# A change to a kernel

A Trainium2 kernel in Tile. Each change is traced through the code before it is run; then its result is given, and at the end why.

## The inputs

From the reference program:

~~~python
kernel_name = 'mk_hybrid_d1_jaxref_r8_52f1ac'
~~~

The reference program's inputs, by name, type and shape:

~~~text
L0_attn_a_x: float32 [1, 2048, 256]
L0_attn_a_Wq: float32 [256, 256]
L0_attn_a_bq: float32 [256]
L0_attn_a_Wk: float32 [64, 256]
L0_attn_a_bk: float32 [64]
L0_attn_a_Wv: float32 [64, 256]
L0_attn_a_bv: float32 [64]
L0_attn_a_Wo: float32 [256, 256]
L0_attn_a_bo: float32 [256]
L0_attn_b_Wq: float32 [256, 256]
L0_attn_b_Wk: float32 [256, 256]
L0_attn_b_Wv: float32 [256, 256]
L0_attn_b_Wo: float32 [256, 256]
L0_ffn_gate_W_packed: int32 [2048, 128]
L0_ffn_gate_scales: float32 [2048, 8]
L0_ffn_up_W_packed: int32 [2048, 128]
L0_ffn_up_scales: float32 [2048, 8]
L0_ffn_down_W_packed: int32 [256, 1024]
L0_ffn_down_scales: float32 [256, 64]
~~~

## The kernel

This version passes the check below. Parts that the changes do not touch are left out, as marked.

~~~python
from contextlib import ExitStack
from itertools import zip_longest
import concourse.bass as bass
import concourse.tile as tile
from concourse import mybir
from concourse._compat import with_exitstack
from concourse.masks import make_identity
F32 = mybir.dt.float32
F32R = mybir.dt.float32r
BF16 = mybir.dt.bfloat16
U8 = mybir.dt.uint8
U32 = mybir.dt.uint32
I32 = mybir.dt.int32
FP8 = mybir.dt.float8e4
AF = mybir.ActivationFunctionType
ALU = mybir.AluOpType
AX = mybir.AxisListType
PSUM = bass.MemoryType.PSUM
P = 128
S = 2048
D = 256
NH = 16
HD = 16
NKV = 4
NG = NH // 4
MLP = 2048
NFC = MLP // P
TB = 512
NB = S // TB
NT = TB // P
EPS = 1e-5
NEG = -(2.0 ** 127)
QK_SCALE = HD ** -0.5
GELU_A = 0.044715
GELU_C = 0.7978845608028654
VW = HD + 1
V_PAD = 32 - VW
def weave(main, side, rest=0):
    done = 0
    for n, step in enumerate(main):
        first, *second = step if isinstance(step, tuple) else (step,)
        first()
        want = min(len(side), -(-(n + 1) * len(side) // max(1, len(main) - rest)))
        while done < want:
            side[done]()
            done += 1
        for f in second:
            f()
    while done < len(side):
        side[done]()
        done += 1
def blend(a, b):
    keyed = [((n + 0.5) / len(a), 0, n, f) for n, f in enumerate(a)]
    keyed += [((n + 0.5) / len(b), 1, n, f) for n, f in enumerate(b)]
    return [f for *_, f in sorted(keyed, key=lambda k: k[:3])]
def cut(steps, n):
    while 0 < n < len(steps) and getattr(steps[n - 1], "open", False):
        n += 1
    return steps[:n], steps[n:]
def holding(f):
    f.open = True
    return f
# ... lines 63 to 88 left out
):
# ... lines 90 to 96 left out
    const = ctx.enter_context(tc.tile_pool(name="const", bufs=1))
    small = ctx.enter_context(tc.tile_pool(name="small", bufs=2))
    pre = ctx.enter_context(tc.tile_pool(name="pre", bufs=1))
    psum = ctx.enter_context(tc.tile_pool(name="psum", bufs=1, space=PSUM))
    dram = ctx.enter_context(tc.tile_pool(name="dram", bufs=1, space=bass.MemoryType.DRAM))
    def ps_s():
        return psum.tile([P, 2, 512], F32, tag="s", name="ps_s", bufs=3)
    def ps_av():
        return psum.tile([P, 512], F32, tag="av", name="ps_av")
    def ps_m():
        return psum.tile([P, 512], F32, tag="m", name="ps_m")
    xt = [const.tile([P, NT, D], F32, tag=f"x{b}", name=f"x{b}") for b in range(NB)]
    def load_x(b, part=slice(0, NT)):
        own = x[b * TB : (b + 1) * TB, :].rearrange("(t p) d -> p t d", p=P)
        nc.sync.dma_start(out=xt[b][:, part], in_=own[:, part])
    def load_w(parts, tag, pool, by):
        width = sum(w.shape[1] for w in parts)
        t = pool.tile([P, 2, width], F32, tag=tag, name=tag)
        at = 0
        for w in parts:
            n = w.shape[1]
            by.dma_start(
                out=t[:, :, at : at + n], in_=w.rearrange("(c p) n -> p c n", p=P)
            )
            at += n
        return t
    first_w = ctx.enter_context(ExitStack())
    once = first_w.enter_context(tc.tile_pool(name="once", bufs=1))
    cos_t = once.tile([P, S // P, HD], F32, tag="cos", name="cos_t")
    sin_t = once.tile([P, S // P, HD], F32, tag="sin", name="sin_t")
    def load_angles(part):
        for t, src in ((cos_t, rope_cos), (sin_t, rope_sin)):
            nc.sync.dma_start(
                out=t[:, part, :], in_=src.rearrange("(t p) d -> p t d", p=P)[:, part]
            )
# ... lines 132 to 134 left out
    bqkv = once.tile([P, D + 2 * 64], F32, tag="bqkv", name="bqkv")
    for src, at in ((bq, 0), (bk, D), (bv, D + 64)):
        n = src.shape[1]
        nc.sync.dma_start(out=bqkv[:, at : at + n], in_=src.broadcast_to([P, n]))
    wqkv_a = load_w([wq_a, wk_a, wv_a], "wqkv_a", once, nc.scalar)
    bo_t = once.tile([P, D], F32, tag="bo", name="bo_t")
    nc.scalar.dma_start(out=bo_t, in_=bo.broadcast_to([P, D]))
    for b in range(1, NB):
        load_x(b)
    load_angles(slice(NT, S // P))
    wo_first = load_w([wo_a], "wo", pre, nc.sync)
    wqkv_second = load_w([wq_b, wk_b, wv_b], "wqkv_b", const, nc.sync)
    neg_half = const.tile([P, NT], F32, tag="neg_half", name="neg_half")
    nc.gpsimd.memset(neg_half, -0.5)
    ident = const.tile([P, P], F32, tag="ident", name="ident")
    make_identity(nc, ident)
    ident_b = const.tile([P, P], BF16, tag="ident_b", name="ident_b")
    nc.vector.tensor_copy(ident_b, ident)
    mask_w = const.tile([P, 2, 2, P], BF16, tag="mask_w", name="mask_w")
    mask_t = const.tile([P, 2, 2, P // 2], BF16, tag="mask_t", name="mask_t")
    nothing = const.tile([P, TB], BF16, tag="nothing", name="nothing")
    nc.vector.memset(nothing, 0.0)
    sel = const.tile([P, 2, P], BF16, tag="sel", name="sel")
    m_pad = const.tile([P, NT, 2, 64], BF16, tag="m_pad", name="m_pad")
    nrot = D + 64
    w_swap = once.tile([P, 2, nrot], F32, tag="w_swap", name="w_swap")
    b_swap = once.tile([P, nrot], F32, tag="b_swap", name="b_swap")
    bias = once.tile([P, 3, 2], F32, tag="bias", name="bias")
    def swapped_columns():
        for dst, src in (
            (b_swap.unsqueeze(1), bqkv[:, :nrot].unsqueeze(1)), (w_swap, wqkv_a[:, :, :nrot])
        ):
            for to, of in ((0, 1), (1, 0)):
                nc.gpsimd.tensor_copy(
                    dst.rearrange("p c (f two) -> p c f two", two=2)[:, :, :, to],
                    src.rearrange("p c (f two) -> p c f two", two=2)[:, :, :, of],
                )
    def turned_biases():
        pt = ps_av()
        for c in range(3):
            n = min(P, nrot - c * P)
            for k, src in ((0, bqkv), (1, b_swap)):
                nc.tensor.matmul(
                    pt[:n, 2 * c + k : 2 * c + k + 1], lhsT=src[0:1, c * P : c * P + n],
                    rhs=ident[0:1, 0:1], start=True, stop=True,
                )
        nc.vector.tensor_copy(bias[:, :2], pt[:, :4].rearrange("p (c k) -> p c k", k=2))
        nc.vector.tensor_copy(bias[:64, 2], pt[:64, 4:6])
    def masks(pool):
        w_f = pool.tile([64, 2, 2, P], F32, tag="w_f", name="w_f")
        t_f = pool.tile([64, 2, 2, P // 2], F32, tag="t_f", name="t_f")
        nc.gpsimd.memset(w_f, 0.0)
        nc.gpsimd.memset(t_f, 0.0)
        def put(to, fill, compare, base, step, row=1):
            nc.gpsimd.affine_select(
                out=to, in_=to, pattern=[[step, to.shape[1]]], compare_op=compare, fill=fill,
                base=base, channel_multiplier=row,
            )
        def triangles():
            for kind, alone in ((0, 63), (1, 0)):
                for part in range(2):
                    put(t_f[:, kind, part, :], NEG, ALU.is_ge, 0, *((-1,) if kind == 0 else (1, -1)))
                part = 1 - kind
                put(t_f[:, kind, part, :], NEG, ALU.not_equal, -alone, 0)
                if kind == 0:
                    put(w_f[:, 0, 0, :64], 1.0, ALU.not_equal, 0, -1)
                    put(w_f[:, 0, 1, 64:127], 1.0, ALU.not_equal, 0, -1)
                    put(w_f[:, 0, 1, :64], 1.0, ALU.not_equal, -alone, 0)
                else:
                    put(w_f[:, 1, 1, 64:], 1.0, ALU.not_equal, 0, -1)
                    put(w_f[:, 1, 0, 1:64], 1.0, ALU.not_equal, -1, -1)
                    put(w_f[:, 1, 0, 64:], 1.0, ALU.not_equal, -alone, 0)
        def both_halves():
            for to, of in ((mask_w, w_f), (mask_t, t_f)):
                nc.vector.tensor_copy(to[:64], of)
                nc.sync.dma_start(out=to[64:], in_=to[:64])
        def picks():
            sel_f = pool.tile([P, 2, P], F32, tag="sel_f", name="sel_f")
            nc.gpsimd.memset(sel_f, 0.0)
            for p in range(2):
                for r in range(2):
                    for h in range(3):
                        nc.gpsimd.affine_select(
                            out=sel_f[:, p, :], in_=sel_f[:, p, :], pattern=[[0, P]],
                            compare_op=ALU.not_equal, fill=1.0, base=-(64 * r + 3 * p + h),
                            channel_multiplier=1,
                        )
            nc.gpsimd.tensor_copy(sel, sel_f)
            nc.gpsimd.memset(m_pad, 0.0)
        return triangles, both_halves, picks
    wg = const.tile([P, 2, MLP], F32, tag="wg", name="wg")
    wu = const.tile([P, 2, MLP], F32, tag="wu", name="wu")
    wd_kept = dram.tile([P, NFC, D], F32, tag="wd_kept", name="wd_kept")
    def layernorm_steps(xb, held):
        def one(i):
            if i == 0:
                held["sums"] = small.tile([P, NT, 6], F32, tag="stats", name="stats")
                held["mv"] = small.tile([P, NT, 2], F32, tag="mv", name="mv")
            nc.vector.bn_stats(held["sums"][:, i, :], xb[:, i, :])
            nc.vector.bn_aggr(held["mv"][:, i, :], held["sums"][:, i, :])
        def root():
            ve = small.tile([P, NT], F32, tag="ve", name="ve")
            nc.vector.tensor_scalar(ve, held["mv"][:, :, 1], EPS, None, ALU.add)
            rstd = small.tile([P, NT], F32, tag="rstd", name="rstd")
            nc.gpsimd.tensor_tensor(rstd, ve, neg_half, ALU.pow)
            held["stats"] = (held["mv"], rstd)
        return [lambda i=i: one(i) for i in range(NT)] + [root]
    def normed(xb, i, stats):
        mv, rstd = stats
        xn = small.tile([P, D], F32, tag="xn", name="xn", bufs=4)
        nc.vector.tensor_scalar(
            xn, xb[:, i, :], mv[:, i, 0:1], rstd[:, i : i + 1], ALU.subtract, ALU.mult
        )
        return xn
    def new_xnT():
        return pre.tile([P, 2, TB], F32, tag="xnT", name="xnT", bufs=2)
    def dequant_steps(pool):
        def unpack(src, scale, results, done):
# ... lines 253 to 255 left out
            def load():
                q = pool.tile([P, TB], I32, tag="dq_q", name="dq_q", bufs=2)
                nc.sync.dma_start(out=q, in_=src) if len(src.shape) == 2 else nc.sync.dma_start(
                    out=q.rearrange("p (c h) -> p c h", h=D), in_=src
                )
                s = pool.tile([P, TB], F32, tag="dq_s", name="dq_s", bufs=2)
                for r in range(8):
                    rows = s[16 * r : 16 * (r + 1), :]
                    row = scale(r)
                    if len(row.shape) == 3:
                        rows = rows.rearrange("p (c h) -> p c h", h=D)
                    nc.gpsimd.dma_start(out=rows, in_=row.broadcast_to(list(rows.shape)))
                held["q"], held["s"] = q, s
            def lowest():
                b8 = pool.tile([P, TB], U8, tag="dq_b", name="dq_b")
                nc.gpsimd.tensor_copy(
                    b8, held["q"].bitcast(U8).rearrange("p (n k) -> p n k", k=4)[:, :, 0]
                )
                held["w"] = b8.bitcast(U32)
            def move(k):
                w = held["w"]
                t = pool.tile([P, n], U32, tag=f"dq_t{k}", name="dq_t")
                v = pool.tile([P, n], U32, tag=f"dq_v{k}", name="dq_v")
# ... lines 279 to 284 left out
                e = pool.tile([P, n], U32, tag=f"dq_e{k}", name="dq_e")
                nc.vector.tensor_tensor(e, t, v, ALU.bitwise_or)
                held[k] = e
            def scaled(k):
                to = results()[k]
                code, sc = held[k].bitcast(FP8), held["s"]
                if len(to.shape) == 3:
                    code = code.rearrange("p (c h) -> p c h", h=D)
                    sc = sc.rearrange("p (c h) -> p c h", h=D)
                nc.vector.scalar_tensor_tensor(to, code, 64.0, sc, ALU.mult, ALU.mult)
                if k == 1 and done:
                    done()
# ... lines 297 to 309 left out
        for k in range(4):
            cc = slice(2 * k, 2 * k + 2)
            held = {}
            def results(held=held):
                if not held:
                    held["t"] = pool.tile([P, 4, D], F32, tag="dq_d", name="dq_d")
                w = held["t"].rearrange("p (c b) h -> p b c h", b=2)
                return w[:, 0], w[:, 1]
            def done(held=held, k=k):
                nc.sync.dma_start(out=wd_kept[:, 4 * k : 4 * k + 4, :], in_=held["t"])
# ... lines 320 to 322 left out
        steps = pieces[0][:1]
# ... lines 324 to 326 left out
    class Attention:
        def __init__(self, first, wqkv):
            self.first, self.wqkv = first, wqkv
            self.kvh = NKV if first else NH
            self.npair = NKV if first else NH // 2
            self.krows = self.kvh * HD
            self.kT, self.vv, self.qT, self.mT, self.att = {}, {}, {}, {}, {}
            self.q_d, self.k_d = {}, {}
            self.owed, self.after = [], []
        def place(self, pool, b):
            kvh = self.kvh
            self.kT[b] = pool.tile([P, self.npair, TB], F32R, tag=f"kT{b}", name=f"kT{b}")
            v_b = pool.tile([P, NT, kvh * VW + V_PAD], F32, tag=f"v{b}", name=f"v{b}")
            nc.gpsimd.memset(v_b[:, :, kvh * VW :], 0.0)
            ones = v_b[:, :, : kvh * VW].rearrange("p t (h c) -> p t h c", c=VW)
            nc.gpsimd.memset(ones[:, :, :, HD : HD + 1], 1.0)
            self.vv[b] = v_b
        def prep_steps(self, b, alone=False, load=False, picks=None, amid=(), fill=None):
            first, wqkv, krows = self.first, self.wqkv, self.krows
            xb = xt[b]
            held = {}
            def norm(i):
                held["xn", i] = normed(xb, i, held["stats"])
            def add_bias():
                for i in range(NT):
                    nc.gpsimd.tensor_tensor(xb[:, i, :], xb[:, i, :], bo_t, ALU.add)
            def turn_x(n):
# ... lines 354 to 359 left out
                else:
                    pt = ps_m()
                for c in range(2):
                    for i in range(2):
                        nc.tensor.transpose(
                            pt[:, (2 * c + i) * P : (2 * c + i + 1) * P],
                            held["xn", 2 * n + i][:, c * P : (c + 1) * P], ident,
                        )
                nc.scalar.copy(
                    held["xnT"][:, :, 2 * n * P : 2 * (n + 1) * P],
                    pt.rearrange("p (c t) -> p c t", c=2),
                )
            def copies(k):
                if k == 0:
                    held["turns"] = self.wk.tile([P, 2, TB], F32, tag="turns", name="turns", bufs=1)
                table = (cos_t, sin_t)[k][:, b * NT : (b + 1) * NT, :]
                rep = self.wk.tile([P, NT, P // HD, HD], F32, tag="rep", name="rep")
                nc.gpsimd.tensor_copy(
                    rep, table.unsqueeze(2).broadcast_to([P, NT, P // HD, HD])
                )
                held["rep", k] = rep
            def turn_angles(k):
                if k == 0 and alone:
                    held["angles"] = ps_s()
                pt = held["angles"][:, k, :] if alone else ps_m()
                for i in range(NT):
                    nc.tensor.transpose(
                        pt[:, i * P : (i + 1) * P],
                        held["rep", k][:, i].rearrange("p h d -> p (h d)"), ident,
                    )
                nc.scalar.copy(held["turns"][:, k, :], pt)
            def project(pt, w, c, n):
                for kc in range(2):
                    nc.tensor.matmul(
                        pt[:n], lhsT=w[:, kc, c * P : c * P + n], rhs=held["xnT"][:, kc, :],
                        start=(kc == 0), stop=(kc == 1),
                    )
            def room(c, swapped):
                return ps_s()[:, 0, :] if alone else ps_m()
            def straight(c, n):
                pt = room(c, 0)
                project(pt, wqkv, c, n)
                plain, r = [
                    self.wk.tile([P, TB], F32, tag=f"r{k}", name="r", bufs=1 + k) for k in range(2)
                ]
                other = self.wk.tile([P, TB], F32, tag="r2", name="r", bufs=2)
                nc.scalar.activation(plain[:n], pt[:n], AF.Identity, bias=bias[:n, c, 0:1])
                for to, of in ((0, 1), (1, 0)):
                    nc.sync.dma_start(
                        out=other[:n].rearrange("(f two) t -> two f t", two=2)[to],
                        in_=plain[:n].rearrange("(f two) t -> two f t", two=2)[of],
                    )
                nc.vector.scalar_tensor_tensor(
                    r[:n], pt[:n], bias[:n, c, 0:1], held["turns"][:n, 0, :], ALU.add, ALU.mult,
                )
                held["straight", c] = r, other
            def rotated(c, n):
                r, other = held["straight", c]
                nc.vector.tensor_tensor(other[:n], other[:n], held["turns"][:n, 1, :], ALU.mult)
                nc.gpsimd.tensor_tensor(r[:n], r[:n], other[:n], ALU.add)
                held["of", c] = r
            def of_chunk(f, c):
                def step():
                    held["of"] = held["of", c]
                    f(c, krows if c == 2 else P)
                return step
            def pair(c, n):
                pt = held["pair", c] = ps_s()
                project(pt[:, 0, :], wqkv, c, n)
                project(pt[:, 1, :], w_swap, c, n)
            def rotated_pair(c, n):
                pt = held["pair", c]
                for swapped in range(2):
                    r = self.wk.tile([P, TB], F32, tag=f"r{swapped}", name="r", bufs=1 + swapped)
                    nc.vector.scalar_tensor_tensor(
                        r[:n], pt[:n, swapped, :], bias[:n, c, swapped : swapped + 1],
                        held["turns"][:n, swapped, :], ALU.add, ALU.mult,
                    )
                    held["r", swapped] = r
                r = self.wk.tile([P, TB], F32, tag="sum", name="sum", bufs=2)
                nc.vector.tensor_tensor(
                    r[:n], held["r", 0][:n], held["r", 1][:n], ALU.add
                )
                held["of"] = r
            def plain(c, n):
                held["of"] = room(c, 0)
                project(held["of"], wqkv, c, n)
            def high(c, n):
                h = pre.tile([P, TB], F32R, tag="high", name="high", bufs=2)
                nc.scalar.copy(h[:n], held["of"][:n])
                held["high"] = h
            def low(c, n):
                to = dram.tile([2, n, TB], F32, tag=f"h{first}{b}{c}", name="h")
                h = held["high"]
                lo = pre.tile([P, TB], F32R, tag="low", name="low", bufs=2)
                nc.sync.dma_start(out=to[0], in_=h[:n].bitcast(F32))
                nc.vector.tensor_tensor(
                    lo[:n], held["of"][:n], h[:n].bitcast(F32), ALU.subtract
                )
                nc.sync.dma_start(out=to[1], in_=lo[:n].bitcast(F32))
                held["halves", c] = (h, lo)
                (self.q_d if c < 2 else self.k_d)[b, c] = to
            def choices():
                nc.gpsimd.memset(picks.bitcast(F32), 0.0)
                for half in range(2):
                    for p in range(2):
                        to = picks[:, p, half].rearrange("k (r h c d) -> k r h c d", r=2, h=2, d=HD)
                        of = ident[:, 2 * HD * p : 2 * HD * (p + 1)]
                        nc.gpsimd.tensor_copy(
                            to[:, :, half],
                            of.rearrange("k (r d) -> k r d", d=HD).unsqueeze(2).broadcast_to(
                                [P, 2, 2, HD]
                            ),
                        )
                    to = picks[:64, 2, half].rearrange("k (r c h d) -> k r c h d", r=2, h=2, d=HD)
                    nc.gpsimd.tensor_copy(
                        to[:, :, :, half],
                        ident[:64, :HD].unsqueeze(1).unsqueeze(1).broadcast_to([64, 2, 2, HD]),
                    )
            def set_keys(c, n):
                pt = ps_s()[:, 0, :]
                for half in range(2):
                    nc.tensor.matmul(
                        pt, lhsT=picks[:n, 2, half], rhs=held["halves", c][half][:n],
                        start=(half == 0), stop=(half == 1),
                    )
                nc.scalar.copy(self.kT[b][:, 0, :], pt)
            def set_queries():
                to = self.qpool.tile([P, 2, TB], F32R, tag="qT", name="qT", bufs=3)
                pt = ps_s()
                for p in range(2):
                    for half in range(2):
                        nc.tensor.matmul(
                            pt[:, p, :], lhsT=picks[:, p, half], rhs=held["halves", 0][half],
                            start=(half == 0), stop=(half == 1),
                        )
                nc.scalar.copy(to[:, 0], pt[:, 0])
                nc.vector.tensor_copy(to[:, 1], pt[:, 1])
                self.qT[b, 0] = to
            def value(n):
                if alone and (n == 0 or not first):
                    held["value"] = ps_av() if first else ps_s()[:, 0, :]
                pt = held["value"] = held["value"] if alone else ps_m()
                at = 2 * krows * n if alone and first else 0
                for i in range(2):
                    to = pt[:, at + i * krows : at + (i + 1) * krows]
                    t = (2 * n + i) * P
                    for c in range(2):
                        nc.tensor.matmul(
                            to, lhsT=held["xnT"][:, c, t : t + P],
                            rhs=wqkv[:, c, D + krows : D + 2 * krows],
                            start=(c == 0), stop=(c == 1),
                        )
            def keep_value(n):
                at = 2 * krows * n if alone and first else 0
                to = self.vv[b][:, 2 * n : 2 * n + 2, : self.kvh * VW].rearrange(
                    "p t (h c) -> p t h c", c=VW
                )[:, :, :, :HD]
                of = held["value"][:, at : at + 2 * krows].rearrange(
                    "p (t h d) -> p t h d", t=2, d=HD
                )
                if first:
                    bias_v = bqkv[:, D + krows :].rearrange("p (h d) -> p h d", d=HD)
                    for i in range(2):
                        nc.vector.tensor_tensor(to[:, i], of[:, i], bias_v, ALU.add)
                else:
                    nc.scalar.copy(to, of)
            def values():
                for n in range(2):
                    value(n)
                    keep_value(n)
            steps = layernorm_steps(xb, held)
            steps += [lambda k=k: copies(k) for k in range(2)] if first else []
            steps += [lambda i=i: norm(i) for i in range(NT)]
            steps += [add_bias] if first and not alone else []
            if first:
                steps.append(lambda: turn_angles(0))
                steps += [lambda: fill(4)] if picks else []
                steps.append(lambda: turn_angles(1))
            steps += [lambda: turn_x(0), lambda: turn_x(1)]
            steps.insert(len(steps) - 1, turned_biases) if first and alone else None
            if first and not alone:
                keep = lambda n: (value(n), keep_value(n))
                of = lambda f, c: lambda: f(c, krows if c == 2 else P)
                steps += [of(straight, 0), lambda: keep(0), of(rotated, 0), of(straight, 2)]
                steps += [of_chunk(high, 0), of_chunk(low, 0), of(rotated, 2), of(straight, 1)]
                steps += [of_chunk(high, 2), of_chunk(low, 2), of(rotated, 1), lambda: keep(1)]
                steps += [of_chunk(high, 1), of_chunk(low, 1), lambda: self.load_k(b, 2)]
                return steps
            steps += [choices] if picks else []
            if picks:
                of = lambda f, c: lambda: f(c, krows if c == 2 else P)
                steps.append(lambda: fill(3))
                steps += [of(f, c) for c in (2, 0) for f in (pair, rotated_pair, high, low)]
                steps += [of(pair, 1), lambda: set_keys(2, krows), lambda: fill(2), set_queries]
                steps.append(lambda: fill(3))
                steps += [lambda: self.load_k(b, 2, 1), lambda: self.load_q(b, 1)]
                for step, idle in zip(amid, (0, 0, 1, 1, 2, 2, 2, 0, 1)):
                    steps += [step, lambda idle=idle: fill(idle)]
                steps[-1:-1] = [lambda: value(0), lambda: value(1)]
                self.after = [lambda: keep_value(0), lambda: keep_value(1)]
                self.after += [of(f, 1) for f in (rotated_pair, high, low)]
                self.after += [lambda: self.load_q(b, 2), add_bias]
                return steps
            else:
                kc = [*range(2, (D + krows + P - 1) // P)]
                for c in [*kc, 0, 1] if alone else [0, *kc, 1]:
                    n = min(P, D + krows - c * P)
                    if c == 1 and alone:
                        steps.append(values)
                    steps.append(holding(lambda c=c, n=n: plain(c, n)))
                    steps += [holding(lambda c=c, n=n: high(c, n)), lambda c=c, n=n: low(c, n)]
                    if c >= 2:
                        steps.append(lambda c=c: self.load_k(b, c))
                    elif c == 0 and load:
                        steps += [lambda g=g: self.load_q(b, g) for g in range(2)]
            if not alone:
                for n in range(2):
                    steps.append(lambda n=n: (value(n), keep_value(n)))
            return steps
        def load_k(self, b, c, done=0):
            p0 = 4 * (c - 2)
            for r in range(2):
                for half in range(2):
                    of = self.k_d[b, c][half]
                    if self.first:
                        src = of.rearrange("(h d) t -> d h t", d=HD)
                    else:
                        src = of.rearrange("(h r d) t -> r d h t", r=2, d=HD)[r]
                    for copy in range(2):
                        row = 64 * r + 32 * copy + 16 * half
                        nc.gpsimd.dma_start(
                            out=self.kT[b][row : row + HD, p0 + done : p0 + 4, :].bitcast(F32),
                            in_=src[:, done:],
                        )
        def load_q(self, b, g):
            to = self.qpool.tile([P, 2, TB], F32R, tag="qT", name="qT", bufs=3)
            rows = slice(64 * (g % 2), 64 * (g % 2) + 64)
            for half in range(2):
                src = self.q_d[b, g // 2][half, rows].rearrange("(h r d) t -> r d h t", r=2, d=HD)
                for r in range(2):
                    for copy in range(2):
                        row = 64 * r + 32 * half + 16 * copy
                        nc.sync.dma_start(out=to[row : row + HD].bitcast(F32), in_=src[r])
            self.qT[b, g] = to
        def key_rows(self, c, g, p, r, at):
            return self.kT[c][64 * r : 64 * r + 64, g if self.first else 2 * g + p, at]
        @staticmethod
        def add_mask(pt, kind, at):
            for part in range(2):
                to = slice(at + 64 * part, at + 64 * part + 64)
                for r in range(2):
                    rows = slice(64 * r, 64 * r + 64)
                    nc.tensor.matmul(
                        pt[:, r, to], lhsT=mask_w[rows, kind, part, :],
                        rhs=mask_t[rows, kind, part, :], start=False, stop=(part == 1),
                    )
        def settle(self, kind=None):
            due = [f for k, f in self.owed if kind in (None, k)]
            if due:
                due, self.owed = self.owed, []
                for _, f in due:
                    f()
        def max_steps(self, b, g):
            held = {}
            def scores(i, c, p):
                if not held:
                    held["mx"] = self.wk.tile([P, NT, 4, NB], F32, tag="mx", name="mx")
# ... lines 628 to 630 left out
                for r in range(2):
                    nc.tensor.matmul(
                        pt[:, r, :w],
                        lhsT=self.qT[b, g][64 * r : 64 * r + 64, p, i * P : (i + 1) * P],
# ... lines 635 to 637 left out
                def masked():
                    self.add_mask(pt, 0, w - P)
                    reduced()
                def reduced():
                    nc.vector.tensor_reduce(
                        held["mx"][:, i, 2 * p : 2 * p + 2, c], pt[:, :, :w], AX.X, ALU.max
                    )
# ... lines 645 to 648 left out
            def gather():
                self.settle()
                nm = self.wk.tile([P, NT, 4], F32, tag="nm", name="nm")
# ... lines 652 to 657 left out
                less = self.wk.tile([P, NT, 2, 2], F32, tag="rest", name="rest")
# ... lines 659 to 663 left out
            def turn():
                pt = ps_m()
                for _ in range(4 if (b, g) <= (1, 0) else 0):
                    nc.tensor.matmul(
                        pt, lhsT=sel[:, 0, :], rhs=nothing, start=True, stop=True
                    )
                for i in range(NT):
                    nc.tensor.matmul(
                        pt[:, i * P : (i + 1) * P],
                        lhsT=m_pad[:, i].rearrange("p r c -> p (r c)"), rhs=ident_b,
                        start=True, stop=True,
                    )
                self.mT[b, g] = self.wk.tile([P, TB], BF16, tag="mT", name="mT")
# ... lines 677 to 680 left out
        def value_steps(self, b, g):
            nk = NT * (b + 1)
            held = {"pending": []}
            def values(half):
                self.settle()
                kt, q0, es_ = held["pending"][0]
                whole = (b, g) == (NB - 1, NG - 1)
                few = whole or TB - q0 <= TB // 2
                if half == 1:
                    held["pending"].pop(0)
                if few and half != whole:
                    return
                if kt == 0 and half == whole:
                    held["av"] = ps_av()
                own = slice(q0, TB) if few else slice(*((q0, TB // 2), (TB // 2, TB))[half])
                for j in range(4):
                    h = g if self.first else 4 * g + j
                    nc.tensor.matmul(
                        held["av"][32 * j : 32 * j + 32, own],
                        lhsT=self.vv[kt // NT][:, kt % NT, h * VW : h * VW + 32],
                        rhs=es_[j // 2][:, j % 2, own],
                        start=(kt == 0 and half == whole), stop=(kt == nk - 1),
                    )
            def pair(kt, p):
# ... lines 705 to 709 left out
                for r in range(2):
                    nc.tensor.matmul(
                        pt[:, r, q0:], lhsT=sel[64 * r : 64 * r + 64, p, :],
                        rhs=self.mT[b, g][64 * r : 64 * r + 64, q0:], start=True, stop=False,
                    )
                for r in range(2):
                    nc.tensor.matmul(
                        pt[:, r, q0:], lhsT=self.key_rows(kt // NT, g, p, r, keys),
                        rhs=self.qT[b, g][64 * r : 64 * r + 64, p, q0:],
                        start=False, stop=not diagonal,
                    )
                e = self.wk.tile([P, 2, TB], F32, tag="e", name="e", bufs=4)
                def masked():
                    self.add_mask(pt, 1, q0)
                    exponentials()
                def exponentials():
                    nc.scalar.activation(e[:, :, q0:], pt[:, :, q0:], AF.Exp, scale=QK_SCALE)
# ... lines 727 to 734 left out
            def end():
                values(0)
                values(1)
                o = pre.tile([P, TB], F32, tag="o", name="o")
                nc.scalar.copy(o, held["av"])
                held["o"] = o
            def divide():
                o = held["o"]
                pt = ps_m()
                for i in range(NT):
                    nc.tensor.transpose(
                        pt[:, i * P : (i + 1) * P], o[:, i * P : (i + 1) * P], ident
                    )
                heads = pt.rearrange("p (t j c) -> p t j c", t=NT, c=32)
                rec = small.tile([P, NT, 4], F32, tag="rec", name="rec")
                nc.vector.reciprocal(rec, heads[:, :, :, HD])
                if g == 0:
                    self.att[b] = pre.tile([P, NT, NG, 4, HD], F32, tag="att", name="att")
                nc.vector.tensor_tensor(
                    self.att[b][:, :, g], heads[:, :, :, :HD],
                    rec.unsqueeze(3).broadcast_to([P, NT, 4, HD]), ALU.mult,
                )
            steps = []
            for kt in range(nk):
                for p in range(2):
                    scored = lambda kt=kt, p=p: pair(kt, p)
                    steps.append((scored, lambda p=p: values(p)) if kt else scored)
            return steps, end, divide
        def out_steps(self, b):
            held = {}
            def turn(n):
                pt = ps_m()
                for i in range(2):
                    flat = self.att[b][:, 2 * n + i].rearrange("p g j c -> p (g j c)")
                    for c in range(2):
                        nc.tensor.transpose(
                            pt[:, (2 * i + c) * P : (2 * i + c + 1) * P],
                            flat[:, c * P : (c + 1) * P], ident,
                        )
                aT = pre.tile([P, 2, 2, P], F32, tag="aT", name="aT")
                nc.scalar.copy(aT, pt.rearrange("p (i c t) -> p i c t", i=2, c=2))
                held[n] = aT
            def project(n):
                po = ps_m()
                for i in range(2):
                    for c in range(2):
                        nc.tensor.matmul(
                            po[:, i * D : (i + 1) * D], lhsT=held[n][:, i, c, :],
                            rhs=self.wo[:, c, :], start=(c == 0), stop=(c == 1),
                        )
                to = xt[b][:, 2 * n : 2 * n + 2, :]
                nc.vector.tensor_tensor(
                    to, po.rearrange("p (i d) -> p i d", i=2), to, ALU.add
                )
            return [lambda n=n, f=f: f(n) for n in range(2) for f in (turn, project)]
        def run(self, extra, beside):
            units = [(b, g) for b in range(NB) for g in range(NG)]
            room = [0 if n < NG else 9 if n + 1 == len(units) else 2 * (g < 3 or b + 1 == NB)
                    for n, (b, g) in enumerate(units)]
            shares = [-(-len(extra) * sum(room[: n + 1]) // sum(room)) for n in range(len(units))]
            given, ending, ahead, early = 0, [], [], None
            def zeros():
                pt = ps_m()
                for _ in range(2):
                    nc.tensor.matmul(
                        pt, lhsT=sel[:, 0, :], rhs=nothing, start=True, stop=True
                    )
            for n, (b, g) in enumerate(units):
                lead, more = [], []
                if g == 0 and b > 0:
                    more += self.out_steps(b - 1)
                if g == 0 and b + 1 < NB:
                    ahead = self.prep_steps(b + 1)
                    third = len(ahead) / 3
                    few = [round(third) - (1 if b else 2), round(third) + (1 if b else 2) + 2 * self.first, len(ahead)]
                if g < 3 and b + 1 < NB:
                    part, ahead = cut(ahead, few[g])
                    more += part
                if shares[n] > given:
                    more = blend(more, extra[given : shares[n]])
                    given = shares[n]
                if n == 0 and self.after:
                    lead, more = self.after[:2], self.after[2:] + more
                elif n + 2 < len(units):
                    self.load_q(*units[n + 2])
                maxima, turn = [], None
                if n + 1 < len(units):
                    maxima, turn = early or self.max_steps(*units[n + 1])
                    early = None
                    if g == 2 and 0 < b < NB - 1:
                        others, then = self.max_steps(b + 1, 0)
                        half = len(maxima) // 2
                        maxima = maxima[:half] + blend(maxima[half:-1], others[:4]) + maxima[-1:]
                        early = others[4:], then
                else:
                    more = blend(more, beside)
                steps, end, divide = self.value_steps(b, g)
                for at, step in zip((0, 2), ending):
                    scored, *summed = steps[at] if isinstance(steps[at], tuple) else (steps[at],)
                    steps[at] = (scored, step, *summed)
                if turn:
                    scored, summed = steps[-1]
                    steps[-1] = (turn, scored, summed)
                if (b, g) == (0, 3):
                    maxima = blend(maxima[:-1], [zeros] * 8) + maxima[-1:]
                first = len(maxima) * 3 // len(steps)
                weave(steps[:3], lead + maxima[:first])
                weave(steps[3:], blend(maxima[first:], more) if maxima else more, rest=3)
                ending = [end, divide]
            end()
            return [divide] + self.out_steps(NB - 1)
    class Mlp:
        def __init__(self, last):
            self.last = last
            self.xnT = {}
        def prep_steps(self, b):
            held = {}
            def norm(i):
                held["xn", i] = normed(xt[b], i, held["stats"])
            def turn(i):
                if i == 0:
                    self.xnT[b] = new_xnT()
                xn = held["xn", i].rearrange("p (f two) -> p two f", two=2)
                pt = ps_m()
                for c in range(2):
                    nc.tensor.transpose(pt[:, c * P : (c + 1) * P], xn[:, c, :], ident)
                nc.scalar.copy(
                    self.xnT[b][:, :, i * P : (i + 1) * P],
                    pt[:, : 2 * P].rearrange("p (c t) -> p c t", c=2),
                )
            return (
                layernorm_steps(xt[b], held) + [lambda i=i: norm(i) for i in range(NT)]
                + [lambda i=i: turn(i) for i in range(NT)]
            )
        def run(self, sides, downs):
            with tc.tile_pool(name="ff", bufs=2, reuse_waits="tile") as ff:
                wd = ff.tile([P, NFC, D], F32, tag="wd", name="wd", bufs=1)
                nc.sync.dma_start(out=wd, in_=wd_kept)
                for b in range(NB):
                    inter = ff.tile([P, NFC, TB], F32, tag="inter", name="inter", bufs=1)
                    def features(fc, b=b, inter=inter):
                        pt = ps_s()
                        for k, w in ((0, wg), (1, wu)):
                            for c in range(2):
                                nc.tensor.matmul(
                                    pt[:, k, :], lhsT=w[:, c, fc * P : (fc + 1) * P],
                                    rhs=self.xnT[b][:, c, :], start=(c == 0), stop=(c == 1),
                                )
                        gate, up = pt[:, 0, :], pt[:, 1, :]
                        t = ff.tile([P, TB], F32, tag="t", name="t", bufs=3)
# ... lines 885 to 895 left out
                    def down(i, part, b=b, inter=inter, held={}):
                        if part == 0:
                            held["po"] = ps_m() if i % 2 else ps_av()
                        po = held["po"]
                        for fc in range(4 * part, 4 * part + 4):
                            nc.tensor.matmul(
                                po[:, :D], lhsT=inter[:, fc, i * P : (i + 1) * P],
                                rhs=wd[:, fc, :], start=(fc == 0), stop=(fc == NFC - 1),
# ... lines 904 to 917 left out
    at = Attention(True, wqkv_a)
    with tc.tile_pool(name="wk1", bufs=2) as wk, tc.tile_pool(name="kv1", bufs=1) as kv:
        at.wk = at.qpool = wk
        with tc.tile_pool(name="init", bufs=1) as pool:
            zeros = pool.tile([P, TB], BF16, tag="zeros", name="zeros")
# ... lines 923 to 925 left out
            at.place(kv, 0)
            idle = ps_m()
            def fill(n):
                for _ in range(n):
                    nc.tensor.matmul(idle, lhsT=zeros[:, :P], rhs=zeros, start=True, stop=True)
            fill(22)
            spread = pool.tile([P, 3, 2, P], F32R, tag="spread", name="spread")
# ... lines 933 to 945 left out
        with tc.tile_pool(name="dq", bufs=1, reuse_waits="tile") as pool:
            left = at.run(dequant_steps(pool), mlps[0].prep_steps(0))
    first_w.close()
    at = Attention(False, wqkv_second)
    with tc.tile_pool(name="kv20", bufs=1, reuse_waits="tile") as kv0, tc.tile_pool(
        name="wk2", bufs=2, reuse_waits="tile"
    ) as wk:
        at.qpool, at.wk = kv0, wk
        def place():
            at.place(kv0, 0)
            at.wo = load_w([wo_b], "wo", pre, nc.sync)
        steps, turn = at.max_steps(0, 0)
# ... lines 958 to 961 left out
        with tc.tile_pool(name="kv2", bufs=1, reuse_waits="tile") as kv:
# ... lines 963 to 966 left out
def kernel(**inputs):
# ... lines 968 to 970 left out
    def weight(name):
        return np.ascontiguousarray(np.asarray(inputs[name]).T)
    def row(name):
        return np.ascontiguousarray(inputs[name]).reshape(1, -1)
    def features(name):
        a = np.asarray(inputs[name]).T
        a = a.reshape(a.shape[0], MLP // 256, P, 2).transpose(0, 1, 3, 2)
        return np.ascontiguousarray(a).reshape(-1, MLP)
    inv_freq = np.float32(1.0) / np.float32(10000.0) ** (
        np.arange(0, HD, 2, dtype=np.float32) / np.float32(HD)
    )
    freqs = np.arange(S, dtype=np.float32)[:, None] * inv_freq[None, :]
    cos = np.repeat(np.cos(freqs), 2, axis=1)
    sin = np.stack((-np.sin(freqs), np.sin(freqs)), axis=-1).reshape(S, HD)
    a, b, f = "L0_attn_a_", "L0_attn_b_", "L0_ffn_"
    arrays = {
# ... lines 987 to 999 left out
    args = [
        nc.dram_tensor(name, v.shape, mybir.dt.from_np(v.dtype), kind="ExternalInput").ap()
        for name, v in arrays.items()
    ]
    args.append(nc.dram_tensor("out", (S, D), F32, kind="ExternalOutput").ap())
# ... lines 1005 to 1009 left out
~~~

## The check

Each version is built for the chip and then run in the instruction-level simulator with its race detector on. The run must end, and the outputs must be finite and agree with the reference within bounds. A version can fail by a data race, a semaphore race, a deadlock, NaN or inf, wrong values, a read of memory that it has not written, or a refusal by the build. The simulator fills memory that was never written with NaN and refuses most reads of bytes that still belong to an earlier tile. Tile gives a tile its slot at its first write; tiles of one tag take their slots in the order in which the code first writes them, while other ready work may be reordered; a deadlock over slots is found when the kernel is built.

## Change 1, to the kernel above

~~~diff
--- before.py
+++ after.py
@@ -172,14 +172,15 @@
     def turned_biases():
         pt = ps_av()
         for c in range(3):
-            n = min(P, nrot - c * P)
             for k, src in ((0, bqkv), (1, b_swap)):
+                n = min(P, nrot - c * P) if k else P
                 nc.tensor.matmul(
                     pt[:n, 2 * c + k : 2 * c + k + 1], lhsT=src[0:1, c * P : c * P + n],
                     rhs=ident[0:1, 0:1], start=True, stop=True,
                 )
         nc.vector.tensor_copy(bias[:, :2], pt[:, :4].rearrange("p (c k) -> p c k", k=2))
-        nc.vector.tensor_copy(bias[:64, 2], pt[:64, 4:6])
+        nc.vector.tensor_copy(bias[:, 2, 0:1], pt[:, 4:5])
+        nc.vector.tensor_copy(bias[:64, 2, 1:2], pt[:64, 5:6])
     def masks(pool):
         w_f = pool.tile([64, 2, 2, P], F32, tag="w_f", name="w_f")
         t_f = pool.tile([64, 2, 2, P // 2], F32, tag="t_f", name="t_f")
@@ -398,12 +399,12 @@
                 return ps_s()[:, 0, :] if alone else ps_m()
             def straight(c, n):
                 pt = room(c, 0)
-                project(pt, wqkv, c, n)
+                project(pt, wqkv, c, P)
                 plain, r = [
                     self.wk.tile([P, TB], F32, tag=f"r{k}", name="r", bufs=1 + k) for k in range(2)
                 ]
                 other = self.wk.tile([P, TB], F32, tag="r2", name="r", bufs=2)
-                nc.scalar.activation(plain[:n], pt[:n], AF.Identity, bias=bias[:n, c, 0:1])
+                nc.scalar.activation(plain, pt, AF.Identity, bias=bias[:, c, 0:1])
                 for to, of in ((0, 1), (1, 0)):
                     nc.sync.dma_start(
                         out=other[:n].rearrange("(f two) t -> two f t", two=2)[to],
@@ -413,6 +414,21 @@
                     r[:n], pt[:n], bias[:n, c, 0:1], held["turns"][:n, 0, :], ALU.add, ALU.mult,
                 )
                 held["straight", c] = r, other
+                if c == 2:
+                    held["values"] = plain
+            def turn_values():
+                pt = ps_m()
+                for i in range(NT):
+                    nc.tensor.transpose(
+                        pt[:, i * krows : (i + 1) * krows],
+                        held["values"][krows:, i * P : (i + 1) * P], ident[krows:, krows:],
+                    )
+                nc.vector.tensor_copy(
+                    self.vv[b][:, :, : self.kvh * VW].rearrange(
+                        "p t (h c) -> p t h c", c=VW
+                    )[:, :, :, :HD],
+                    pt[:, : NT * krows].rearrange("p (t h d) -> p t h d", t=NT, d=HD),
+                )
             def rotated(c, n):
                 r, other = held["straight", c]
                 nc.vector.tensor_tensor(other[:n], other[:n], held["turns"][:n, 1, :], ALU.mult)
@@ -541,10 +557,10 @@
             if first and not alone:
                 keep = lambda n: (value(n), keep_value(n))
                 of = lambda f, c: lambda: f(c, krows if c == 2 else P)
-                steps += [of(straight, 0), lambda: keep(0), of(rotated, 0), of(straight, 2)]
-                steps += [of_chunk(high, 0), of_chunk(low, 0), of(rotated, 2), of(straight, 1)]
-                steps += [of_chunk(high, 2), of_chunk(low, 2), of(rotated, 1), lambda: keep(1)]
-                steps += [of_chunk(high, 1), of_chunk(low, 1), lambda: self.load_k(b, 2)]
+                steps += [of(straight, 2), turn_values, of(straight, 0), of(rotated, 2)]
+                steps += [of(rotated, 0), of(straight, 1), of_chunk(high, 0), of_chunk(low, 0)]
+                steps += [of_chunk(high, 2), of_chunk(low, 2), of(rotated, 1), lambda: self.load_k(b, 2)]
+                steps += [of_chunk(high, 1), of_chunk(low, 1)]
                 return steps
             steps += [choices] if picks else []
             if picks:
@@ -806,7 +822,7 @@
                 if g == 0 and b + 1 < NB:
                     ahead = self.prep_steps(b + 1)
                     third = len(ahead) / 3
-                    few = [round(third) - (1 if b else 2), round(third) + (1 if b else 2) + 2 * self.first, len(ahead)]
+                    few = [round(third) - (1 if b else 2), round(third) + (1 if b else 2) + 4 * self.first, len(ahead)]
                 if g < 3 and b + 1 < NB:
                     part, ahead = cut(ahead, few[g])
                     more += part
~~~

### Trace

1. The diff, hunk by hunk.
 - `turned_biases`: for `k == 0` the width becomes `P`, so chunk 2 fills `pt[:128, 4:5]`. The last copy splits into `bias[:, 2, 0:1]` and `bias[:64, 2, 1:2]`.
 - `straight`: projects `P` columns, writes all of `plain` (tag `r0`, one buffer), and keeps it as `held["values"]` for `c == 2`.
 - `turn_values`: new. It takes one `ps_m` bank, four PE transposes from partitions 64..127, and one VectorE copy into `self.vv[b]`.
 - Step list: `keep(0)` and `keep(1)` go, chunk 2 comes first, and `straight(1)` now precedes `high(0)` and `low(0)`.
 - `run`: `2 * self.first` becomes `4 * self.first` in `few[1]`.

2. Widths in `turned_biases`. `nrot` is 320 and `bqkv` has `D + 2 * 64` = 384 columns. For c = 2, k = 0 the slice is 256:384, inside `bqkv`. For k = 1 it is 256:320 (n = 64), the end of `b_swap`. Columns 320:384 are filled by the load `(bv, D + 64)`. `pt[:, 4:5]` has all 128 rows written before its copy, and `pt[:64, 5:6]` has its 64. The cell `bias[64:, 2, 1]` stays unwritten; its only reader is `rotated_pair` with `bias[:n, c, swapped : swapped + 1]`, where n is `krows` = 64 for c = 2. Every matmul there has `start=True` and none accumulates, so clearing bits across the bank loses nothing.

3. `project(pt, wqkv, c, P)`. For c = 2, `w[:, kc, 256:384]` fits `wqkv_a`, 384 wide. Rows 0..63 of `pt` are K and rows 64..127 are V, since `load_w([wq_a, wk_a, wv_a], ...)` puts V at column 320, the same `D + krows` that `value` uses. The activation reads `pt` in full and `bias[:, 2, 0:1]` in full, both written. The pair DMAs and the `scalar_tensor_tensor` still use `[:n]` with n = 64, so K is handled as before.

4. Is `turn_values` legal and are its indices right? Input `held["values"][64:, i*128:(i+1)*128]` is [64, 128] and `ident[64:, 64:]` is [64, 64] with ones on its own diagonal; both start at partition 64. Output is `pt[:, 64*i : 64*i+64]`, [128, 64]; the last trip i = 3 ends at column 256, 1 KiB of a 2 KiB bank. All operands are F32, so the transpose's paired 2-byte writes do not arise. The four transposes share one row tile, so the collision that the Trainium skill's PSUM page describes between different row tiles in one bank does not occur among them. The previous `ps_m` tile, written by the full-height projection, must be read and released before this one gets the bank.

5. Does the copy land where the readers look? The source `(t h d)` has t = 4, h = 4, d = 16. The destination is the first 4 * 17 = 68 columns, seen as [P, 4, 4, 17], cut to `:HD`. Column 16 of each head keeps the ones from `place`. Token `i*128 + p` goes to partition p, tile i, as `value` and `keep_value` did with `t = (2 * n + i) * P`. The bias has already entered `plain`, which replaces the add of `bias_v`. VectorE reads one PSUM input and writes fp32 to SBUF. All 4 tiles are written in one step, so dropping `keep(1)` leaves no gap.

6. Does the single `r0` buffer lose V? The order is `straight(2)`, `turn_values`, `straight(0)`. The transposes are traced before the next `plain` is written, and the release of a tile depends on all its accessors, so `straight(0)` waits for the two pair DMAs and the transposes.

7. Is `q_d[b+1, 0]` set before `self.load_q(*units[n + 2])` runs at unit (b, 2)? Steps before the list: 5 layernorm, 2 copies, 4 norm, 1 add_bias, 2 angles, 2 turn_x = 16. Old total 31, with `low(0)` at position 22; old shares were 8 + 14 and 9 + 13, both 22. New list: 4 + 4 + 4 + 2 = 14, total 30, `third` = 10. `low(0)` is at position 24. For b = 0 the shares are 8 and 10 + 2 + 4 = 16; for b = 1, 2 they are 9 and 10 + 1 + 4 = 15. Both sum to 24, so `low(0)` is exactly the last step of unit g = 1. None of these steps carries `open`, so `cut` does not extend. For the second attention the factor is 0, unchanged.

8. The other dictionary reads. `load_k(b, 2)` follows `low(2)` directly enough: high 2, low 2, rotated 1, load_k. `low(1)` is last and runs at g = 2, before unit (b+1, 0) asks for `q_d[b+1, 1]` through `load_q(b+1, 2)`. The early maxima at g = 2 take keys at an order that lies partly in left-out lines of `max_steps`; `load_k` moves from ninth of nine remaining steps to fourth of six, so it is emitted earlier, not later.

9. Tag `r1` has 2 buffers. In the new order r(2) and r(0) are live when `straight(1)` wants r(1), because `high(0)`, `low(0)`, `high(2)`, `low(2)` come after it. Can this be a cycle? The write of r(1) needs r(0) or r(2) released. r(0) is released by `high(0)` and `low(0)`, which need `rotated(0)` (traced earlier), and slots of `high` and `low` with two buffers each. Neither needs `ps_m`, the `pt` that `straight(1)` holds meanwhile, nor r(1). ACT's copy in `high(0)` stands behind the activation of `straight(1)`, which needs `pt` and the `r0` slot, not r(1). On VectorE the subtraction of `low(0)` stands behind the blocked write in code order, but it is of another tag and ready, so it may be scheduled first.

10. Does that hold if r(2)'s slot is the one wanted? `high(2)` and `low(2)` also depend only on `rotated(2)`, already traced, and on the same two tags. Woven steps that want `ps_m`, such as `turn` or `divide`, wait longer for the bank, but none of the four steps reads their results. No slot cycle appears. This rests on the scheduler moving ready work past a slot wait, so it remains the least certain place.

11. Tag `r2`, two buffers: other(2) and other(0) end in `rotated(2)` and `rotated(0)`, both before `straight(1)` asks for other(1). `held["of", c]` is set by `rotated` before each `of_chunk`, and each `low` follows its own `high`, so `held["high"]` is the right tile.

12. Weighing: values, widths, bias coverage and step counts agree. The riskiest new access is the first write of the third `r` tile while two are live; `of_chunk(high, 0), of_chunk(low, 0)`, which need nothing from it, free a slot. A slot deadlock is the residual danger. The forecast is a pass.

Verdict before the run: it passes the check (chance of passing: 75 in 100).

### Result

The version deadlocked.

~~~text
DeadlockException: Deadlock detected!
Tile r_979 (needed by I-984, InstTensorScalarPtr from kernel.py::413) is waiting for a slot of tag 'r1' of pool 'wk1' (bufs=2); all of that tag's slots are held by r_933, r_952.
Tile ps_m_1038 (needed by I-1039, InstMatmult from kernel.py::683) is waiting for a slot of tag 'm' of pool 'psum' (bufs=1); all of that tag's slots are held by ps_m_975.
If the tiles on a line above must be live at the same time, raise bufs= for their tag or give some of them another tag.
  line 1021, in kernel: with tile.TileContext(nc) as tc:
~~~

## Trying a fix

Tag `r1` of pool `wk1` has two slots. In the new list `straight(2)` and `straight(0)` take them, as r_933 and r_952, and `straight(1)` asks for r_979 before either sum has been split. I-984 is its `scalar_tensor_tensor`. r_952 is released only after the subtraction in `low(0)`, and r_933 after that in `low(2)`; both are VectorE work traced behind I-984. The escape in steps 9 and 10, moving that subtraction ahead of the slot wait, evidently did not happen. I-984 also reads ps_m_975, so ps_m_1038 waits behind it. The list line putting `of(straight, 1)` ahead of `high(0)` and `low(0)` set this off. A repair can end one `r` tile first; reordering does so without a third 512-column buffer.

~~~diff
--- before.py
+++ after.py
@@ -559,5 +559,5 @@
                 of = lambda f, c: lambda: f(c, krows if c == 2 else P)
                 steps += [of(straight, 2), turn_values, of(straight, 0), of(rotated, 2)]
-                steps += [of(rotated, 0), of(straight, 1), of_chunk(high, 0), of_chunk(low, 0)]
+                steps += [of(rotated, 0), of_chunk(high, 0), of_chunk(low, 0), of(straight, 1)]
                 steps += [of_chunk(high, 2), of_chunk(low, 2), of(rotated, 1), lambda: self.load_k(b, 2)]
                 steps += [of_chunk(high, 1), of_chunk(low, 1)]
~~~

With `high(0)` and `low(0)` traced before `straight(1)`, all readers of r(0) precede the third request, so at most two tiles of `r1` are live in code order. `low(0)` moves from position 24 to 23, still within the 24 steps given to units 0 and 1, and `load_k` keeps its place. V by transpose is untouched. The remaining risk is a second fault, in the values or the order of left-out steps, that the deadlock hid. Chance of passing: 82 in 100.

The patched version passed the check.

The run confirms that reading out chunk 0 before `straight(1)` cures the deadlock, and that values and counts hold in the check; the patched version was not run on a chip. It does not show how the scheduler picks among waiting VectorE work. Nor does it show that a repair must end one `r` tile first: the message also offers more buffers or another tag, and neither was tried. The patch gives up the projection of chunk 1 ahead of `high(0)` and `low(0)`; V by transpose stays.

## Why change 1 failed

The rule that decides the case comes from `bufs=1 + k` with k = 1 and from the message: a third `r` tile needs the readers of an earlier one done. Before the change, the list ran `of_chunk(high, 0), of_chunk(low, 0)` after the second `straight` and ahead of the third, so two slots were enough.

On a chip. The build stops while the instructions are being ordered, so no program exists and nothing reaches a chip.

The trace in hindsight. Step 9 reached the right place and closed it wrongly: "it is of another tag and ready, so it may be scheduled first." That work may be reordered was taken as a promise that it would pass a VectorE write stuck on a slot.

Step 10 repeated this with "No slot cycle appears". It also did not place `high(2)` and `low(2)`: step 7's own count, 24 of 30, puts them at 25 and 26, in the next unit's share and so after the `turn` that waits for `ps_m`.

The printed code gave the warning: three `straight` calls ahead of the first `high`, and `ps_m` with one buffer held by `straight(1)` until its blocked VectorE read.

The counts in step 7 hold. Step 12 did name a slot deadlock as the residual danger, but it repeated the false step: its `high(0)` and `low(0)` "free a slot" only if they run while the write of the third `r` tile is blocked. The patched version needs no such overtaking.

To carry over. When steps that share a tag are reordered, count its live tiles at each new first write, and where no slot would be free, have the readers that free one written before it. Do not count on later work of the same engine passing the blocked write, least of all when that write also holds a single-buffer PSUM tile.
